# A change to a kernel

A Trainium2 kernel in raw Bass. Each change is traced through the code before it is run; then its result is given, and at the end why.

## The inputs

From the reference program:

~~~python
kernel_name = 'mk_recurrent_d2_jaxref_r8_7eb036'
~~~

The reference program's inputs, by name, type and shape:

~~~text
L0_attn_x: float32 [32, 256, 128]
L0_attn_Wq: float32 [128, 128]
L0_attn_Wk: float32 [128, 128]
L0_attn_Wv: float32 [128, 128]
L0_attn_Wo: float32 [128, 128]
L0_ffn_centroids: float32 [8, 128]
L0_ffn_ln_g: float32 [8, 128]
L0_ffn_ln_b: float32 [8, 128]
L0_ffn_W1: float32 [8, 128, 512]
L0_ffn_b1: float32 [8, 512]
L0_ffn_W2: float32 [8, 512, 128]
L0_ffn_b2: float32 [8, 128]
L1_attn_w_r: float32 [128, 128]
L1_attn_w_k: float32 [128, 128]
L1_attn_w_v: float32 [128, 128]
L1_attn_w_g: float32 [128, 128]
L1_attn_w_o: float32 [128, 128]
L1_attn_time_maa_k: float32 [128]
L1_attn_time_maa_v: float32 [128]
L1_attn_time_maa_r: float32 [128]
L1_attn_time_maa_g: float32 [128]
L1_attn_time_decay: float32 [16]
L1_attn_time_faaaa: float32 [16]
L1_attn_ln_g: float32 [128]
L1_attn_ln_b: float32 [128]
L1_ffn_gate_w: float32 [128, 8]
L1_ffn_gate_b: float32 [8]
L1_ffn_w1: float32 [8, 128, 512]
L1_ffn_b1: float32 [8, 512]
L1_ffn_w2: float32 [8, 512, 128]
L1_ffn_b2: float32 [8, 128]
~~~

## The kernel

This version passes the check below. Parts that the changes do not touch are left out, as marked.

~~~python
from collections import namedtuple
from contextlib import ExitStack
import concourse.bass as bass
from concourse import mybir
ALU = mybir.AluOpType
ACT = mybir.ActivationFunctionType
F32 = mybir.dt.float32
I32 = mybir.dt.int32
U32 = mybir.dt.uint32
AX = mybir.AxisListType
P = 128
B, L, D = 32, 256, 128
TOK = B * L
# ... lines 14 to 17 left out
E, F = 8, 512
FC = F // P
HEADS, HN = 16, 8
SLOT = 256
HALVES = SLOT // P
CHOICES = (1, 2)
WHOLE = tuple(TOK * c // SLOT - 1 for c in CHOICES)
SINGLES = E + 1
FIRST_SINGLE, PERIOD = 7, (4, 8)
TILES = tuple(n + SINGLES for n in WHOLE)
# ... lines 28 to 34 stand in the diff
YB = 4
PT, PAIRS = 2 * GT, G // 2
GOT_BEFORE = 16 * PAIRS // YB
# ... lines 38 to 41 left out
HUGE = 3.0e38
ENGINES = 5
WB = 4
# ... lines 45 to 51 stand in the diff
REGION = TOK + SLOT
REGION_BLOCKS = REGION // P
ROOT_AFTER = (None, None, None, 2, 6)
# ... lines 55 to 58 left out
C_B1 = (0, E * FC)
C_LNG = 2 * E * FC
# ... lines 61 to 65 left out
class Steps:
    def __init__(self, sem, per=0):
        self.sem, self.per, self.base, self.n = sem, per, 0, 0
    def at(self, i):
        assert self.n in (0, self.per), (self.n, self.per)
        self.base, self.n = i * self.per, 0
    def one(self):
        self.n += 1
        return 1
    def all(self):
        return self.base + self.n
# ... lines 77 to 86 stand in the diff
    return table[:, first:first + n * SINGLES].rearrange("p (a b) -> p a b", b=n)[:, :, n - 1]
def of_whole(table, numbers, la):
    n = PERIOD[la]
    first = FIRST_SINGLE + 1 - n
    pieces = [(table[:, 0:first], numbers[:, 0:first])] if first else []
    return pieces + [(table[:, first:first + n * SINGLES].rearrange("p (a b) -> p a b", b=n)[:, :, 0:n - 1],
                      numbers[:, first:first + (n - 1) * SINGLES].rearrange("p (a b) -> p a b", b=n - 1))]
def program(nc, a, out):
    with ExitStack() as ctx:
        def sb(name, shape, dt=F32):
            return ctx.enter_context(nc.sbuf_tensor(name, shape, dt))
        def sem(name):
            return ctx.enter_context(nc.semaphore(name))
        X = sb("X", [P, NT, D])
        XN_ROWS = sb("XN_ROWS", [P, NT, ROW])
        XN, TAG = XN_ROWS[:, :, 0:D], XN_ROWS[:, :, D:ROW]
        S = sb("S", [P, NT, D])
        XN2 = sb("XN2", [P, NT, D])
        KV = [XN2[:, par * NT // 2:(par + 1) * NT // 2, :].rearrange("p a b -> p (a b)") for par in range(2)]
        TOEP = sb("TOEP", [P, HEADS, 2 * P])
        COLS = sb("COLS", [P, P])
        IDENT = sb("IDENT", [P, P])
        UPPER = sb("UPPER", [P, P])
        ONES = sb("ONES", [P, P])
        BLOCK = sb("BLOCK", [P, D + HEADS])
        ZERO4 = sb("ZERO4", [P, 1])
# ... lines 113 to 119 stand in the diff
        TU = sb("TU", [P, HEADS])
        LW = sb("LW", [P, HEADS])
        WVM = sb("WVM", [P, HEADS])
        GB = sb("GB", [P, E])
        GWT = sb("GWT", [P, E])
        WA = sb("WA", [P, 4, D])
        WT = sb("WT", [P, 5, D])
        B2 = sb("B2", [P, E, D])
        MX = sb("MX", [P, 2, NT])
        IDX = sb("IDX", [P, NT])
        CNT = sb("CNT", [P, 5, E])
        TE = sb("TE", [P, MAXT], I32)
        TEF = sb("TEF", [P, MAXT])
        TR = sb("TR", [P, MAXT], I32)
# ... lines 134 to 136 left out
        WTS = sb("WTS", [P, 3, NT])
        ARENA = sb("ARENA", [P, WORDS])
        def carve(space=None, begin=0):
            space = ARENA if space is None else space
            at, words = [begin], space.shape[-1]
            def take(*shape):
                n = 1
                for s in shape:
                    n *= s
                v = space[:, at[0]:at[0] + n]
                at[0] += n
                assert at[0] <= words, at[0]
                if len(shape) == 2:
                    v = v.rearrange("p (a b) -> p a b", a=shape[0])
                if len(shape) == 3:
                    v = v.rearrange("p (a b c) -> p a b c", a=shape[0], b=shape[1])
                return v
            return take
# ... lines 155 to 161 stand in the diff
        passed = sem("passed")
        td_in = sem("td_in")
        cols_in = sem("cols_in")
        params_in = sem("params_in")
        wa_in = sem("wa_in")
        wv_meaned = sem("wv_meaned")
        b2_in = sem("b2_in")
        rows_zeroed = sem("rows_zeroed")
        consts_made = sem("consts_made")
        pool_steps = sem("pool_steps")
        cols_turned = sem("cols_turned")
        cols_kept = sem("cols_kept")
        zero_filled = [sem(f"zero_filled{i}") for i in range(2)]
        ranks_kept = sem("ranks_kept")
        slots_made = sem("slots_made")
        tiles_made = sem("tiles_made")
        singles_made = sem("singles_made")
        lw_made = sem("lw_made")
        exp_made = sem("exp_made")
        toep_cut = sem("toep_cut")
        x_in = [sem(f"x_in{i}") for i in range(4)]
        empty_made = sem("empty_made")
        expo_made = sem("expo_made")
        tails_filled = sem("tails_filled")
        counts_made = sem("counts_made")
        out_done = sem("out_done")
        def some(layer, names):
            names = names.split()
            return namedtuple("Sems", names)(*(sem(f"{n}_{layer}") for n in names))
# ... lines 191 to 193 left out
        D0 = some("d0", "sent0 sent1")
        E0 = some("e0", "scaled summed")
        table_steps = sem("table_steps")
# ... lines 197 to 204 stand in the diff
        CB = [some(la, "u_steps u_made silu_made post_steps x_made") for la in range(2)]
        AT = some("a0", "turned xt_made qkv_made ek_made eq_made v_made phi_steps phi_made "
                        "aug_made masked num_made out_steps out_made o_turned ot_kept s_made s_kept")
# ... lines 208 to 210 left out
        def rounds(eng, first, count, body, ways=2, turns=1):
            with eng.Fori(0, count // (ways * turns)) as it:
# ... lines 213 to 221 stand in the diff
        def arrive(sp):
            sp.sem_inc(phase_done, 1)
        def barrier(eng, n):
            eng.drain().then_inc(phase_done, 1)
            eng.wait_ge(phase_done, ENGINES * n)
        def row(arr, g, j):
            return arr[:, bass.ds(g * GT + j, 1), :].rearrange("p a d -> p (a d)")
        def grp(arr, g):
            return arr[:, bass.ds(g * GT, GT), :]
        t1 = carve(XN2[:].rearrange("p a d -> p (a d)"))
        EMPTY = t1(FILL * ROW)
        TAIL = t1(E, 2, ROW)
# ... lines 234 to 263 left out
        A_XT = [t3(GT, P) for _ in range(LEAD)]
# ... lines 265 to 267 left out
        A_KF = [t3(GT, D) for _ in range(2)]
        A_VA = [t3(GT, D + HEADS) for _ in range(2)]
        A_QF = [t3(GW) for _ in range(2)]
# ... lines 271 to 273 left out
        A_OT = t3(GW)
        A_ND = PS[:, 5:7, :].rearrange("p b (j c) -> p (b j) c", j=2)
# ... lines 276 to 284 stand in the diff
        F_Y = [t4(HALVES, D) for _ in range(2)]
        F_PAR = [t4(FC + 2) for _ in range(2)]
        F_B2 = [t4(D) for _ in range(2)]
        F_Z = [t4(HALVES, D) for _ in range(2)]
        F_U = [t4(HALVES, D) for _ in range(2)]
        t7 = carve()
        M_Y = [t7(PT, D) for _ in range(PAIRS)]
        M_T = [t7(PT, P) for _ in range(2)]
        M_ST = [t7(PT, 6) for _ in range(4)]
        M_SM = [t7(9, PT) for _ in range(4)]
        t5 = carve()
        C_Y = [t5(2 * GT, D) for _ in range(YB)]
        C_G = [t5(GT, D) for _ in range(2)]
# ... lines 298 to 314 left out
        def load_b2(sp, la):
            src = a[f"L{la}_ffn_b2"].rearrange("(o e) d -> o (e d)", o=1).to_broadcast([P, E * D])
            sp.dma_start(B2[:].rearrange("p e d -> p (e d)"), src).then_inc(b2_in, 16)
        def load_hidden(sp, la, e, q):
            w1 = a["L1_ffn_w1" if la else "L0_ffn_W1"]
            sp.dma_start(F_W1[q], w1.rearrange("e d f -> d e f")[:, bass.ds(e, 1), :]
                         .rearrange("p e f -> p (e f)")).then_inc(w_in[q], 16)
        def load_result(sp, la, e, q):
            w2 = a["L1_ffn_w2" if la else "L0_ffn_W2"]
# ... lines 324 to 330 stand in the diff
            def load(i, par, use):
                hold(sp, RW.turned, i + 1)
                sp.dma_start(R_XS[par], grp(XN, i)).then_inc((RW.xs_in0, RW.xs_in1)[par], 16)
            for i in range(2):
# ... lines 335 to 350 stand in the diff
                else:
                    hold(sp, f.xf_made, t + CREDIT - WB + 1)
                load_rows(sp, la, t, q)
                sp.wait_ge(f.h_made, t + CREDIT - WB + 1)
# ... lines 355 to 370 stand in the diff
                sp.wait_ge((f.y_out0, f.y_out1)[t % 2], stored(la, t))
        def sp_fetch_y(sp):
            def fetch(g):
# ... lines 374 to 376 left out
                for i in range(CHOICES[1]):
                    rows = ybuf[i * TOK:(i + 1) * TOK, :].rearrange("(i p j) d -> p i j d", p=P, j=PT)
                    sp.dma_start(C_Y[q][:, i * GT:(i + 1) * GT, :],
                                 rows[:, g // 2, g % 2 * GT:(g % 2 + 1) * GT, :]).then_inc(got[q], 16)
            def store(g):
# ... lines 382 to 399 left out
        def pool_dispatch(pool):
# ... lines 401 to 409 left out
            def cut_heads(heads):
                for h in heads:
                    pool.wait_ge(exp_made, h + 1)
                    d = TOEP[:, h, 0:P]
                    pool.affine_select(out=d, in_=d, compare_op=ALU.is_ge, fill=0.0, base=-1,
                                       pattern=[[1, P]], channel_multiplier=-1).then_inc(toep_cut, 1)
# ... lines 416 to 423 left out
        def pe_norm(pe):
            s = LNS
            def turn(i):
                pe.wait_ge(s.xn_made, i + 1)
                if i >= 2:
                    pe.wait_ge(s.xt_made, i - 1)
                for j in range(PT):
                    last = pe.transpose(PS[:, 2 * (i % 2) + j // GT, j % GT * P:(j % GT + 1) * P],
                                        XN[:, i * PT + j, :], IDENT[:])
                last.then_inc(s.xn_turned, 1)
# ... lines 434 to 452 left out
        def pe_linear_attention(pe):
            def turn(g):
                pe.wait_ge(N0.xn_made, g + 1)
                if g >= LEAD:
                    pe.wait_ge(N0.lg_kept, g)
                for j in range(GT):
                    last = pe.transpose(PS[:, TURN_BANKS[g], j * P:(j + 1) * P], XN[:, g * GT + j, :], IDENT[:])
                last.then_inc(AT.turned, 1)
            def ranks(p, bank):
                pe.wait_ge(N0.onehot_made, p + 1)
                at = PS[:, bank, P // 2:P]
# ... lines 464 to 522 left out
            def body(g):
                par = g % 2
                if g + 1 < G:
                    project(g + 1)
                if g == 0:
                    pe.wait_ge(N0.lg_kept, LEAD)
                sums(g, par)
                if g > 0:
                    turn_back(g - 1)
                if g + LEAD < G:
                    turn(g + LEAD)
                if g == G - 3:
                    totals()
                apply(g, par)
                if g > 0:
                    final(g - 1)
                if g + LEAD < G:
                    logits(g + LEAD)
# ... lines 541 to 555 left out
        def pe_experts(pe, la, last_turn=None, last_final=None):
            f, n = FF[la], TILES[la]
# ... lines 558 to 560 left out
            loads = LOADS_BEFORE[la]
            def turn(t, q, use):
                par = q % 2
                if la == 0:
                    pe.wait_ge(E0.scaled, t + 1)
                else:
# ... lines 567 to 573 stand in the diff
                par = q % 2
# ... lines 575 to 581 stand in the diff
                last.then_inc(f.h_made, 1)
            def result(t, q, use):
# ... lines 584 to 600 stand in the diff
            turn(1, 1, 0)
            if la:
                pe.wait_ge(RW.s_kept, CREDIT + G - 1)
            hidden(0, 0, 0)
            if la:
                last_turn()
                turn(2, 2, 0)
# ... lines 608 to 617 stand in the diff
            def turn(g, par, use):
                pe.wait_ge(xs_in[par], 16 * (use + 1))
                pe.wait_ge(RW.xt_made, g)
                if not (isinstance(g, int) and g < 2):
                    pe.wait_ge(RW.g_kept, g - 1)
                for j in range(GT):
                    last = pe.transpose(PS[:, 0, j * P:(j + 1) * P], R_XS[par][:, j, :], IDENT[:])
                last.then_inc(RW.turned, 1)
            def project_kvr(g, first=False):
# ... lines 627 to 629 left out
                if not first:
# ... lines 631 to 640 left out
            def project_g(g):
                pe.wait_ge(RW.xt_made, g + 2 if not isinstance(g, int) or g + 2 <= G else G)
# ... lines 643 to 668 left out
            def turn_back(g):
                pe.wait_ge(RW.yn_made, g + 1)
                pe.wait_ge(RW.yg_made, g)
                pe.wait_ge(RW.k_kept, g + 3 if not isinstance(g, int) or g + 3 <= G else G)
                pe.wait_ge(RW.kv_added, g + 3 if not isinstance(g, int) or g + 3 <= G else G)
# ... lines 674 to 676 left out
            def final(g):
                pe.wait_ge(RW.yg_made, g + 1)
                pe.wait_ge(RW.v_kept, g + 4 if not isinstance(g, int) or g + 4 <= G else G)
# ... lines 680 to 683 left out
            def body(g, par, use, has=(1, 1, 1, 1)):
                chunk(g, par, 0)
                if not has[1]:
                    pe.wait_ge(ranks_kept, 1)
                chunk(g, par, 1)
                if has[2]:
                    project_kvr(g + 1, not has[0])
                chunk(g, par, 2)
                if has[0]:
                    final(g - 2)
                if has[3]:
                    turn(g + 2, par, use + 1)
                chunk(g, par, 3)
                if has[2]:
                    project_g(g + 1)
                if has[1]:
                    turn_back(g - 1)
# ... lines 701 to 714 left out
        def act_merge(act):
# ... lines 716 to 719 left out
            def apply(i):
                act.wait_ge(s.rs_made, i + 1)
                for j in range(PT):
                    last = nc.scalar.activation(XN[:, i * PT + j, :], X[:, i * PT + j, :], ACT.Identity,
                                                scale=M_SM[i % 4][:, 7, j:j + 1], bias=M_SM[i % 4][:, 8, j:j + 1])
# ... lines 725 to 740 left out
        def act_linear_attention(act):
# ... lines 742 to 782 left out
            def decays(heads):
                act.wait_ge(lw_made, 2)
                act.wait_ge(expo_made, 1)
                for h in heads:
                    nc.scalar.activation(TOEP[:, h, :], EXPO, ACT.Exp, scale=LW[:, h:h + 1]).then_inc(exp_made, 1)
            def body(g):
                if g + 1 < G:
                    exps(g + 1, (g + 1) % 2)
                if g > 0:
                    keep_out(g - 1)
                if g + LEAD < G:
                    keep_turned(g + LEAD)
                if g > 0:
                    keep_s(g - 1)
                if g + LEAD + 1 < G:
                    normalize(g + LEAD + 1)
                if g + LEAD < G:
                    keep_logits(g + LEAD)
                for b in range(3, len(BATCHES)):
                    if g == ROOT_AFTER[b]:
                        root(b)
                if 2 <= g < 10:
                    decays(range(2 * (g - 2), 2 * (g - 1)))
# ... lines 806 to 824 left out
            for g in range(G):
                body(g)
            keep_out(G - 1)
            keep_s(G - 1)
        def act_experts(act, la, func, last_affine=None, last_keep=None):
            f = FF[la]
            act.sem_inc(f.hid_made, CREDIT)
# ... lines 832 to 843 stand in the diff
                for c in range(FC):
                    last = nc.scalar.activation(
                        F_H[par][:, c, 0:n], PS[:, 2 + 2 * par + c // 2, (c % 2) * SLOT:(c % 2) * SLOT + n],
                        func, bias=F_PAR[par][:, c:c + 1])
# ... lines 848 to 875 stand in the diff
                act.wait_ge(got[q], GOT_BEFORE + 16 * CHOICES[1] * (use + 1))
                act.wait_ge(b.u_made, g + CREDIT - 1)
                for j in range(GT):
                    last = nc.scalar.activation(PS[:, q % 2, j * D:(j + 1) * D], C_Y[q][:, j, :], ACT.Identity,
                                                scale=WTS[:, 0, bass.ds(g * GT + j, 1)])
                last.then_inc(w0_made, 1)
            def silu(g, par):
                act.wait_ge(b.u_made, g + CREDIT + 1)
                act.wait_ge(b.post_steps, g + CREDIT - 1)
                nc.scalar.activation(PS[:, C_SILU + par, :], PS[:, C_TOTAL + par, :], ACT.Silu).then_inc(b.silu_made, 1)
            def body(g, q, use):
                first_choice(g, q, use)
                silu(g - 1, (q - 1) % 2)
# ... lines 889 to 897 left out
        def act_recurrence(act):
# ... lines 899 to 940 left out
            def body(g, par, use, has=(1, 1, 1, 1)):
                if has[1]:
                    squares(g - 1, 1 - par)
                if has[2]:
                    keep_kvr(g + 1, 1 - par)
                if has[1]:
                    roots(g - 1)
                if has[0]:
                    keep_s(g - 2)
                if has[3]:
                    keep_turned(g + 2, par)
                if has[1]:
                    affine(g - 1)
                if has[2]:
                    gates(g + 1, 1 - par, not has[1])
# ... lines 956 to 965 left out
        def variance_stages(v, s, k, st, sm):
            def sums():
                v.wait_ge(s.ln_steps, k.all())
                v.tensor_tensor(sm[:, 0, :], st[:, :, 1], st[:, :, 4], ALU.add).then_inc(s.ln_steps, k.one())
                v.tensor_tensor(sm[:, 1, :], st[:, :, 1], st[:, :, 4], ALU.subtract)
                v.tensor_tensor(sm[:, 2, :], st[:, :, 2], st[:, :, 5], ALU.add).then_inc(s.ln_steps, k.one())
            def squares():
                v.wait_ge(s.ln_steps, k.all())
                v.scalar_tensor_tensor(out=sm[:, 3, :], in0=sm[:, 1, :], scalar=D / 4.0, in1=sm[:, 1, :],
                                       op0=ALU.mult, op1=ALU.mult).then_inc(s.ln_steps, k.one())
                v.tensor_scalar(sm[:, 0, :], sm[:, 0, :], 0.5, None, ALU.mult).then_inc(s.ln_steps, k.one())
            def both():
                v.wait_ge(s.ln_steps, k.all())
                v.tensor_tensor(sm[:, 4, :], sm[:, 2, :], sm[:, 3, :], ALU.add).then_inc(s.ln_steps, k.one())
# ... lines 980 to 984 left out
        def dve_norm(v):
# ... lines 986 to 992 left out
            def variances(b):
# ... lines 994 to 1001 left out
                v.tensor_tensor(sm[2], st[:, :, 2], st[:, :, 5], ALU.add).then_inc(s.ln_steps, k.one())
                v.wait_ge(s.ln_steps, k.all())
                v.scalar_tensor_tensor(out=sm[3], in0=sm[1], scalar=D / 4.0, in1=sm[1], op0=ALU.mult, op1=ALU.mult)
                v.tensor_scalar(sm[MEAN], sm[0], 0.5, None, ALU.mult).then_inc(s.ln_steps, k.one())
                v.wait_ge(s.ln_steps, k.all())
                v.tensor_tensor(sm[4], sm[2], sm[3], ALU.add).then_inc(s.ln_steps, k.one())
                v.wait_ge(s.ln_steps, k.all())
                v.tensor_scalar(sm[1], sm[4], LN_EPS / D, LN_EPS * LN_EPS, ALU.mult, ALU.add)
                v.tensor_scalar(sm[VAR], sm[4], 1.0 / D, LN_EPS, ALU.mult, ALU.add).then_inc(s.rt_steps, kr.one())
# ... lines 1011 to 1013 left out
            def scales(b):
# ... lines 1015 to 1017 left out
                v.reciprocal(N_SM[:, RS:RS + 2, tiles], N_SM[:, SD:SD + 2, tiles]).then_inc(s.rt_steps, kr.one())
# ... lines 1019 to 1023 left out
            def step(ins):
                ins.then_inc(s.rt_steps, kr.one())
                v.wait_ge(s.rt_steps, kr.all())
            def choose(p):
                tiles = slice(p * PT, (p + 1) * PT)
                lg, eq, code = D_LG[:, tiles, :], D_EQ[:, tiles, :], D_CODE[:, tiles, :]
                best, first = MX[:, 0, tiles], IDX[:, tiles]
# ... lines 1031 to 1089 left out
        def dve_merge(v, choose):
# ... lines 1091 to 1098 left out
            def moments(i):
# ... lines 1100 to 1103 left out
                last.then_inc(s.ln_steps, k.one())
# ... lines 1105 to 1114 left out
            def logits(i):
                v.wait_ge(s.logits_made, i + 1)
                v.tensor_tensor(pair(LG, i), PS[:, 4 + i % 2, 0:PT * E].rearrange("p (t e) -> p t e", e=E),
                                GB[:].unsqueeze(1).to_broadcast([P, PT, E]), ALU.add).then_inc(s.lg_kept, 1)
# ... lines 1119 to 1135 left out
        def dve_route(v):
            c, r = CHOICES[1], RT
            k = Steps(r.rt_steps)
            def step(ins):
                ins.then_inc(r.rt_steps, k.one())
                v.wait_ge(r.rt_steps, k.all())
            def choose(first, n):
# ... lines 1143 to 1145 left out
                for i in range(c):
                    at = IDX if i else TAG[:, :, 1]
# ... lines 1148 to 1212 left out
        def dve_linear_attention(v):
            kp, ko = Steps(AT.phi_steps, 2), Steps(AT.out_steps, 2)
            stats, variances, scales, choose, count, slots, begins, tiles = dve_norm(v)
            def phi(g, par):
# ... lines 1217 to 1219 left out
                v.tensor_scalar(A_E, A_E, 1.0, None, ALU.min).then_inc(AT.phi_steps, kp.one())
                v.wait_ge(AT.eq_made, g + 1)
                v.tensor_scalar(A_E2, A_E2, 1.0, None, ALU.min).then_inc(AT.phi_steps, kp.one())
# ... lines 1223 to 1234 left out
            def divide(g):
                ko.at(g)
                v.wait_ge(AT.num_made, g + 1)
                v.tensor_scalar(A_DD, A_DEN, DEN_EPS, None, ALU.add).then_inc(AT.out_steps, ko.one())
                v.wait_ge(AT.out_steps, ko.all())
                v.reciprocal(A_DD, A_DD).then_inc(AT.out_steps, ko.one())
# ... lines 1241 to 1245 left out
            def body(g):
                for b in range(3, len(BATCHES)):
                    if g == ROOT_AFTER[b] + 1:
                        scales(b)
                mask(g)
                if g + 1 < G:
                    phi(g + 1, (g + 1) % 2)
                if g % 2 == 0:
                    if g < G - 2:
                        slots(g // 2)
                else:
                    if g < G - 3:
                        count((g + 1) // 2)
                    if g == G - 3:
                        slots(PAIRS - 1)
                if g == G - 1:
                    begins()
                divide(g)
                if g == G - 1:
                    tiles()
                if g % 2 == 0 and g // 2 + 1 < PAIRS:
                    choose(g // 2 + 1)
                    if g == G - 4:
                        count(PAIRS - 1)
                for i in STATS_IN.get(g, ()):
                    last = stats(i)
                    if i + 1 == BATCHES[batch_of(i)][1]:
                        last.then_inc(N0.ln_steps, 1)
                        variances(batch_of(i))
                if 8 <= g < 12:
                    for h in range(4 * (g - 8), 4 * (g - 7)):
                        v.wait_ge(toep_cut, h + 1)
                        v.scalar_tensor_tensor(out=TOEP[:, h, 0:P], in0=IDENT[:], scalar=TU[:, h:h + 1],
                                               in1=TOEP[:, h, 0:P], op0=ALU.mult, op1=ALU.add)
# ... lines 1280 to 1304 left out
        def dve_experts(v, la, last_normalize=None, last_gate=None):
# ... lines 1306 to 1308 left out
            def table(ins):
                ins.then_inc(table_steps, ks.one())
                v.wait_ge(table_steps, ks.all())
            def ends():
                base = 2.0 * WHOLE[la]
# ... lines 1314 to 1344 left out
            def singles():
                tef = of_singles(TEF, la)
                v.tensor_reduce(H_PART[:, 0, 0:SINGLES], H_PAST, AX.X, ALU.add)
                table(v.tensor_scalar(tef, H_TE, float(E - 1), None, ALU.min))
                v.tensor_copy(of_singles(TE, la), tef)
                table(v.scalar_tensor_tensor(out=H_PART[:, 1, 0:SINGLES], in0=ITILE[:, 0:SINGLES], scalar=2.0 * WHOLE[la],
                                             in1=H_PART[:, 0, 0:SINGLES], op0=ALU.add, op1=ALU.add))
                v.tensor_copy(of_singles(TR, la), H_PART[:, 1, 0:SINGLES]).then_inc(singles_made, 1)
            kd = Steps(f.dst_steps, 3 if la else 1)
            v.sem_inc(f.xf_made, CREDIT)
            v.sem_inc(f.y_kept, CREDIT)
            if la == 0:
                v.sem_inc(E0.summed, CREDIT)
# ... lines 1358 to 1387 stand in the diff
                    v.tensor_copy(F_PAR[par][:, FC + 1:FC + 2], COLS[:, bass.ds(e + C_LNB, 1)])
                v.tensor_copy(F_PAR[par][:, 0:FC], COLS[:, bass.ds(e * FC + C_B1[la], FC)]
                              ).then_inc(f.par_made, 1)
                destinations(t, q, use)
# ... lines 1392 to 1398 stand in the diff
                                    ALU.mult, ALU.add).then_inc(f.xf_made, 1)
                else:
                    v.tensor_copy(xf, ps).then_inc(f.xf_made, 1)
# ... lines 1402 to 1412 stand in the diff
                    return
                hold(v, f.y_kept, t + 1)
                v.tensor_copy(F_B2[par], b2.rearrange("p e d -> p (e d)")).then_inc(f.b2_made, 1)
            def result(t, q, use):
                par = q % 2
# ... lines 1418 to 1426 stand in the diff
                    return
# ... lines 1428 to 1436 stand in the diff
                if t == 2:
                    past()
                if t == 3:
                    singles()
            if la:
                hold(v, tiles_made, 1)
                chosen = [inputs(0, 0, 0)]
                last_normalize()
                chosen.append(inputs(1, 1, 0))
                last_gate()
            else:
# ... lines 1448 to 1456 stand in the diff
            v.sem_inc(b.post_steps, CREDIT)
            def total(g, q):
                par = q % 2
                v.wait_ge(w0_made, g + 1)
                v.wait_ge(b.silu_made, g - 1 if not isinstance(g, int) else max(g - 1, 0))
                for j in range(GT):
                    y = slice(j * D, (j + 1) * D)
                    last = v.scalar_tensor_tensor(out=PS[:, C_TOTAL + par, y], in0=C_Y[q][:, GT + j, :],
                                                  scalar=WTS[:, 1, bass.ds(g * GT + j, 1)], in1=PS[:, par, y],
# ... lines 1466 to 1473 left out
            def body(g, q, use):
                total(g, q)
                gated(g - 1, (q - 1) % 2)
# ... lines 1477 to 1488 left out
        def dve_recurrence(v, route):
# ... lines 1490 to 1541 left out
            def inverses(g):
                kc.at(g)
                v.wait_ge(RW.sd_made, g + 1)
                v.wait_ge(RW.r_kept, g + 3 if not isinstance(g, int) or g + 3 <= G else G)
                v.reciprocal(PS[:, 3, 0:64], R_SM[:, 2, :]).then_inc(RW.gn_steps, kc.one())
            def normalize(g, par):
                v.wait_ge(RW.gn_steps, kc.all())
                v.tensor_tensor(R_YN.rearrange("p t (h m) -> p h t m", m=HN),
                                R_Y[par].rearrange("p (h t m) -> p h t m", t=GT, m=HN),
                                PS[:, 3, 0:64].rearrange("p (h t) -> p h t", t=GT).unsqueeze(3)
                                .to_broadcast([P, HEADS, GT, HN]), ALU.mult).then_inc(RW.yn_made, 1)
            def last_normalize():
# ... lines 1554 to 1557 left out
                v.tensor_tensor(R_YN.rearrange("p t (h m) -> p h t m", m=HN),
                                R_Y[(G - 1) % 2].rearrange("p (h t m) -> p h t m", t=GT, m=HN),
                                inv.rearrange("p (h t) -> p h t", t=GT).unsqueeze(3)
                                .to_broadcast([P, HEADS, GT, HN]), ALU.mult).then_inc(RW.yn_made, 1)
# ... lines 1562 to 1570 left out
            def body(g, par, use, has=(1, 1, 1, 1)):
                before, other = has[1], 1 - par
                if has[2]:
                    mixes(g + 1, other)
                products(g, par, 0)
                total(g, par, 0)
                products(g, par, 1)
                if before:
                    sum_squares(g - 1)
                total(g, par, 1)
                products(g, par, 2)
                if has[2]:
                    last_products(g + 1, other)
                if before:
                    inverses(g - 1)
                total(g, par, 2)
                if before:
                    normalize(g - 1, other)
                products(g, par, 3)
                total(g, par, 3)
                if before:
                    gate(g - 1, other)
                if has[3]:
                    differences(g + 2, par)
                if isinstance(g, int) and g == 1:
                    route.tiles()
# ... lines 1597 to 1610 left out
        def _(sp):
            row = lambda n: a[n].rearrange("(o d) -> o d", o=1)
            sp.dma_start(TD[:], row("L1_attn_time_decay").to_broadcast([P, HEADS])).then_inc(td_in, 16)
# ... lines 1614 to 1634 left out
            sp.dma_start(GB[:], row("L1_ffn_gate_b").to_broadcast([P, E])).then_inc(params_in, 16)
            sp.dma_start(TU[:], row("L1_attn_time_faaaa").to_broadcast([P, HEADS])).then_inc(params_in, 16)
# ... lines 1637 to 1684 left out
        def _(pool):
            k = Steps(pool_steps)
            def made(ins):
                ins.then_inc(pool_steps, k.one())
                pool.wait_ge(pool_steps, k.all())
            made(pool.memset(TAIL, 0.0))
            made(pool.memset(ONES[:], 1.0))
            made(pool.affine_select(out=IDENT[:], in_=ONES[:], compare_op=ALU.is_equal, fill=0.0, base=0,
                                    pattern=[[1, P]], channel_multiplier=-1))
            made(pool.affine_select(out=UPPER[:], in_=ONES[:], compare_op=ALU.is_gt, fill=0.0, base=0,
                                    pattern=[[1, P]], channel_multiplier=-1))
            bv = BLOCK[:, 0:D].rearrange("p (h n) -> p h n", n=HN)
            ov = ONES[:].rearrange("p (h n) -> p h n", n=HN)
            made(pool.affine_select(out=bv, in_=ov, compare_op=ALU.is_ge, fill=0.0, base=0,
                                    pattern=[[-HN, HEADS], [0, HN]], channel_multiplier=1))
            made(pool.affine_select(out=bv, in_=bv, compare_op=ALU.is_ge, fill=0.0, base=HN - 1,
                                    pattern=[[HN, HEADS], [0, HN]], channel_multiplier=-1))
            made(pool.affine_select(out=BLOCK[:, D:D + HEADS], in_=ONES[:, 0:HEADS], compare_op=ALU.is_ge, fill=0.0,
                                    base=0, pattern=[[-HN, HEADS]], channel_multiplier=1))
            made(pool.affine_select(out=BLOCK[:, D:D + HEADS], in_=BLOCK[:, D:D + HEADS], compare_op=ALU.is_ge,
                                    fill=0.0, base=HN - 1, pattern=[[HN, HEADS]], channel_multiplier=-1))
# ... lines 1706 to 1712 stand in the diff
            made(pool.iota(TAG[:, :, 0].rearrange("p (i j) -> p i j", j=PT), [[P * PT, PAIRS], [1, PT]], base=0,
                           channel_multiplier=PT, allow_small_or_imprecise_dtypes=True))
            for i, eps in enumerate((LN_EPS, DEN_EPS, GN_EPS)):
                made(pool.memset(EPSC[:, i:i + 1], eps))
            pool.memset(ZERO4[:], 0.0).then_inc(consts_made, 1)
            made(pool.iota(TAIL[:, :, :, D], [[SLOT, E], [1, 2]], base=NO_TOKEN + P * FILL, channel_multiplier=2,
                           allow_small_or_imprecise_dtypes=True))
            pool.wait_ge(rows_zeroed, 2)
            pool.iota(EMPTY.rearrange("p (r w) -> p r w", w=ROW)[:, :, D], [[1, FILL]], base=NO_TOKEN,
                      channel_multiplier=FILL, allow_small_or_imprecise_dtypes=True).then_inc(empty_made, 1)
            made(pool.iota(EXPO, [[1, 2 * P]], base=-1, channel_multiplier=-1,
                           allow_small_or_imprecise_dtypes=True))
            pool.affine_select(out=EXPO, in_=EXPO, compare_op=ALU.is_ge, fill=0.0, base=-1,
                               pattern=[[1, 2 * P]], channel_multiplier=-1).then_inc(expo_made, 1)
# ... lines 1727 to 1730 left out
            def kv_products(g, par):
# ... lines 1732 to 1734 left out
                for c in range(3):
# ... lines 1736 to 1738 left out
                    pool.tensor_tensor(
                        KV[par].rearrange("p (a m n) -> p a m n", n=HN, m=HN)[:, of_heads, :, :],
                        k.unsqueeze(2).to_broadcast([P, HEADS, HN, HN]),
                        vals.unsqueeze(3).to_broadcast([P, HEADS, HN, HN]), ALU.mult).then_inc(RW.kv_made, 1)
# ... lines 1743 to 1762 left out
        def _(pe):
# ... lines 1764 to 1773 left out
        def _(act):
# ... lines 1775 to 1784 left out
        def _(v):
# ... lines 1786 to 1822 left out
~~~

## The check

Each version is built for the chip and then run in the instruction-level simulator with its race detector on. The run must end, and the outputs must be finite and agree with the reference within bounds. A version can fail by a data race, a semaphore race, a deadlock, NaN or inf, wrong values, a read of memory that it has not written, or a refusal by the build. The simulator fills memory that was never written with NaN and refuses most reads of bytes that still belong to an earlier tile.

## Change 1, to the kernel above

~~~diff
--- before.py
+++ after.py
@@ -28,7 +28,7 @@
 MAXT = max(TILES)
 THR = TOK // SLOT
 ROW = D + 2
-NO_TOKEN = 2 * TOK + SINGLES * P
+NO_TOKEN = 2 * TOK + 2 * SINGLES * P
 FILL = 16
 FILL_ROWS = -(-(2 * WHOLE[1] + SINGLES + E) // FILL) * FILL * P
 FILLS = FILL_ROWS // (P * FILL)
@@ -45,7 +45,7 @@
 COL_PARAMS = 16 * 11
 PARAMS = 16 * 8
 WA_PARAMS = 16 * 4
-LOADS_BEFORE = ((0,) * WB, tuple((TILES[0] + WB - 1 - q) // WB for q in range(WB)))
+LOADS_BEFORE = ((0,) * 2 * WB, tuple((TILES[0] + WB - 1 - q) // WB for q in range(WB)) * 2)
 CREDIT = 2
 LEAD = 4
 BATCHES = ((0, 1), (1, 3), (3, 8), (8, 12), (12, 16))
@@ -77,10 +77,20 @@
 def single(la, t):
     n = t - FIRST_SINGLE
     return n // PERIOD[la] if n >= 0 and n % PERIOD[la] == 0 else None
-def blocks(la, t):
-    return HALVES if single(la, t) is None else 1
+def blocks(la, t, q):
+    if isinstance(t, int):
+        return HALVES if single(la, t) is None else 1
+    return 1 if q == PERIOD[la] - 1 else HALVES
 def stored(la, t):
-    return 16 * sum(blocks(la, u) for u in range(t % 2, t + 1, 2))
+    return 16 * sum(blocks(la, u, u % PERIOD[la]) for u in range(t % 2, t + 1, 2))
+def stored_at(la, t, q, use, back):
+    if isinstance(t, int):
+        return stored(la, t - back)
+    like, n = q + 2 * PERIOD[la], PERIOD[la]
+    each = (stored(la, like + n - back) - stored(la, like - back)) * WB // n
+    return use * each + stored(la, like - back) - like // WB * each
+def near(la, t, q, use, by):
+    return t + by, (q + by) % PERIOD[la], use + (q % WB + by) // WB
 def of_singles(table, la):
     n = PERIOD[la]
     first = FIRST_SINGLE + 1 - n
@@ -113,7 +123,7 @@
         EPSC = sb("EPSC", [P, 3])
         IE8 = sb("IE8", [P, E])
         ITHR = sb("ITHR", [P, 2, THR])
-        NO_ROW = sb("NO_ROW", [P, SINGLES])
+        NO_ROW = sb("NO_ROW", [P, 2 * SINGLES])
         ITILE = sb("ITILE", [P, MAXT])
         DST = sb("DST", [P, WB, HALVES], U32)
         TD = sb("TD", [P, HEADS])
@@ -155,7 +165,7 @@
         PS = ctx.enter_context(nc.psum_tensor("PS", [P, 8, 512], F32))
         disp = [nc.dram_tensor("disp0", (E * REGION + P * FILL, ROW), F32, kind="Internal").ap(),
                 nc.dram_tensor("disp1", (FILL_ROWS, ROW), F32, kind="Internal").ap()]
-        ybuf = nc.dram_tensor("ybuf", (3 * TOK + SINGLES * P + P * FILL, D), F32, kind="Internal").ap()
+        ybuf = nc.dram_tensor("ybuf", (3 * TOK + 2 * SINGLES * P + P * FILL, D), F32, kind="Internal").ap()
         x_dram = a["L0_attn_x"].rearrange("b (h p) d -> p (b h) d", p=P)
         out_dram = out.rearrange("b (h p) d -> p (b h) d", p=P)
         phase_done = sem("phase_done")
@@ -197,8 +207,8 @@
         w0_made = sem("w0_made")
         RT = some(1, "rt_steps onehot_made ranks_made w_exp")
         SC = some(1, "sent0 sent1")
-        w_in = [sem(f"w_in{q}") for q in range(WB)]
-        rows_in = [sem(f"rows_in{q}") for q in range(WB)]
+        w_in = [sem(f"w_in{q}") for q in range(WB)] * 2
+        rows_in = [sem(f"rows_in{q}") for q in range(WB)] * 2
         got = [sem(f"got{q}") for q in range(YB)]
         FF = [some(la, "turned xf_made h_made "
                        "hid_made y_made dst_steps b2_made par_made y_kept y_out0 y_out1") for la in range(2)]
@@ -213,9 +223,16 @@
                 for u in range(ways * turns):
                     q = (first + u) % ways
                     body(it * (ways * turns) + (first + u), q, it * turns + (first + u) // ways)
-        def each_tile(first, end, body):
-            for t in range(first, end):
-                body(t, t % WB, t // WB)
+        def tile_rounds(eng, la, first, end, body):
+            n, start, stop = PERIOD[la], first, TILES[la] - 2
+            while start < WB + 2 or (stop - start) % n:
+                body(start, start % n, start // WB)
+                start += 1
+            with eng.Fori(0, (stop - start) // n) as it:
+                for u in range(start, start + n):
+                    body(it * n + u, u % n, it * (n // WB) + u // WB)
+            for t in range(stop, end):
+                body(t, t % n, t // WB)
         def hold(eng, s, value):
             eng.wait_ge(s, value)
             eng.sem_inc(passed, 1)
@@ -276,9 +293,9 @@
         A_NUM, A_DEN = A_ND[:, :, 0:D], A_ND[:, :, D:D + HEADS]
         t4 = carve()
         t8 = carve(KV[0])
-        F_W1 = [t8(F) for _ in range(WB)]
-        F_W2 = [t8(FC, D) for _ in range(WB)]
-        F_D = [t4(HALVES, ROW) for _ in range(WB)]
+        F_W1 = [t8(F) for _ in range(WB)] * 2
+        F_W2 = [t8(FC, D) for _ in range(WB)] * 2
+        F_D = [t4(HALVES, ROW) for _ in range(WB)] * 2
         F_C = [t4(HALVES) for _ in range(2)]
         F_X = [t4(SLOT) for _ in range(2)]
         F_H = [t4(FC, SLOT) for _ in range(2)]
@@ -324,7 +341,7 @@
             sp.dma_start(F_W2[q], w2.rearrange("e (c p) d -> p (e c) d", p=P)
                          [:, bass.ds(e * FC, FC), :]).then_inc(w_in[q], 16)
         def first_weights(sp, la, t):
-            e = sp.value_load(TE[0:1, t:t + 1], min_val=0, max_val=E - 1)
+            e = sp.value_load(TE[0:1, bass.ds(t, 1)], min_val=0, max_val=E - 1)
             load_hidden(sp, la, e, t)
             load_result(sp, la, e, t)
         def sp_recurrence(sp):
@@ -335,16 +352,16 @@
                 load(i, i, 0)
             rounds(sp, 2, G - 2, load)
         def load_rows(sp, la, t, q):
-            n = blocks(la, t)
-            at = sp.value_load(TR[0:1, t:t + 1], min_val=0, max_val=disp[la].shape[0] // P - n)
+            n = blocks(la, t, q)
+            at = sp.value_load(TR[0:1, bass.ds(t, 1)], min_val=0, max_val=disp[la].shape[0] // P - n)
             sp.dma_start(F_D[q][:, 0:n, :], disp[la].rearrange("(t p) d -> p t d", p=P)
                          [:, bass.ds(at, n), :]).then_inc(rows_in[q], 16)
         def sp_experts(sp, la):
             f = FF[la]
             def load(t, q, use):
-                if t == FIRST_SINGLE:
+                if blocks(la, t, q) == 1:
                     hold(sp, singles_made, la + 1)
-                e = sp.value_load(TE[0:1, t:t + 1], min_val=0, max_val=E - 1)
+                e = sp.value_load(TE[0:1, bass.ds(t, 1)], min_val=0, max_val=E - 1)
                 if la == 0:
                     hold(sp, E0.scaled, t - WB + 1)
                     hold(sp, f.b2_made, t - WB + 1)
@@ -355,16 +372,16 @@
                 load_hidden(sp, la, e, q)
                 sp.wait_ge(f.y_made, t + CREDIT - WB + 1)
                 load_result(sp, la, e, q)
-            each_tile(WB, TILES[la], load)
+            tile_rounds(sp, la, WB, TILES[la], load)
         def pool_store_y(pool, la):
             f = FF[la]
             def store(t, q, use):
                 hold(pool, f.y_kept, t + CREDIT + 1)
-                for h in range(blocks(la, t)):
+                for h in range(blocks(la, t, q)):
                     pool.indirect_dma_start(
-                        out=ybuf, out_offset=bass.IndirectOffsetOnAxis(ap=DST[:, q, h:h + 1], axis=0),
+                        out=ybuf, out_offset=bass.IndirectOffsetOnAxis(ap=DST[:, q % WB, h:h + 1], axis=0),
                         in_=F_Y[q % 2][:, h, :], in_offset=None).then_inc((f.y_out0, f.y_out1)[q % 2], 16)
-            each_tile(0, TILES[la], store)
+            tile_rounds(pool, la, 0, TILES[la], store)
         def all_stored(sp, la):
             f = FF[la]
             for t in (TILES[la] - 2, TILES[la] - 1):
@@ -567,7 +584,7 @@
                     pe.wait_ge(rows_in[q], 16 * (loads[q] + use + 1))
                 pe.wait_ge(f.xf_made, t + 1)
                 rows = F_D[q][:, :, 0:D] if la else F_Z[par]
-                for h in range(blocks(la, t)):
+                for h in range(blocks(la, t, q)):
                     last = pe.transpose(PS[:, par, h * P:(h + 1) * P], rows[:, h, :], IDENT[:])
                 last.then_inc(f.turned, 1)
             def hidden(t, q, use):
@@ -575,7 +592,7 @@
                 pe.wait_ge(w_in[q], 32 * (loads[q] + use + 1))
                 pe.wait_ge(f.xf_made, t + CREDIT + 1)
                 pe.wait_ge(f.hid_made, t + 1)
-                n = blocks(la, t) * P
+                n = blocks(la, t, q) * P
                 for c in range(FC):
                     last = pe.matmul(PS[:, 2 + 2 * par + c // 2, (c % 2) * SLOT:(c % 2) * SLOT + n],
                                      F_W1[q][:, c * P:(c + 1) * P], F_X[par][:, 0:n], start=True, stop=True)
@@ -584,17 +601,17 @@
                 par = q % 2
                 pe.wait_ge(f.hid_made, t + CREDIT + 1)
                 pe.wait_ge(f.y_kept if la else E0.summed, t + 1)
-                if la and t == 1:
+                if la and isinstance(t, int) and t == 1:
                     pe.wait_ge(RW.s_kept, CREDIT + G)
-                for h in range(blocks(la, t)):
+                for h in range(blocks(la, t, q)):
                     for c in range(FC):
                         last = pe.matmul(PS[:, 6 + par, h * D:(h + 1) * D], F_H[par][:, c, h * P:(h + 1) * P],
                                          F_W2[q][:, c, :], start=(c == 0), stop=(c == FC - 1))
                 last.then_inc(f.y_made, 1)
             def body(t, q, use):
-                turn(t + 1, (q + 1) % WB, use + (q + 1) // WB)
+                turn(*near(la, t, q, use, 1))
                 hidden(t, q, use)
-                result(t - 1, (q - 1) % WB, use + (q - 1) // WB)
+                result(*near(la, t, q, use, -1))
             if la:
                 pe.wait_ge(RW.g_kept, G)
             turn(0, 0, 0)
@@ -608,10 +625,10 @@
                 hidden(1, 1, 0)
                 last_final()
                 result(0, 0, 0)
-            each_tile(1 + la, n - 1, body)
-            hidden(n - 1, (n - 1) % WB, (n - 1) // WB)
+            tile_rounds(pe, la, 1 + la, n - 1, body)
+            hidden(n - 1, (n - 1) % PERIOD[la], (n - 1) // WB)
             for t in (n - 2, n - 1):
-                result(t, t % WB, t // WB)
+                result(t, t % PERIOD[la], t // WB)
         def pe_recurrence(pe):
             xs_in = (RW.xs_in0, RW.xs_in1)
             pe.sem_inc(RW.turned, CREDIT)
@@ -832,12 +849,12 @@
             def scale(t, q, use):
                 act.wait_ge(rows_in[q], 16 * (use + 1))
                 act.wait_ge(f.turned, t + 1)
-                for h in range(blocks(la, t)):
+                for h in range(blocks(la, t, q)):
                     last = nc.scalar.activation(F_Z[q % 2][:, h, :], F_D[q][:, h, 0:D], ACT.Identity,
                                                 scale=F_D[q][:, h, D + 1:D + 2])
                 last.then_inc(E0.scaled, 1)
             def hidden(t, q):
-                par, n = q % 2, blocks(la, t) * P
+                par, n = q % 2, blocks(la, t, q) * P
                 act.wait_ge(f.h_made, t + CREDIT + 1)
                 act.wait_ge(f.par_made, t + 1)
                 act.wait_ge(f.y_made, t + 1)
@@ -848,28 +865,28 @@
                 last.then_inc(f.hid_made, 1)
             def silu(t, q):
                 act.wait_ge(E0.summed, t + CREDIT + 1)
-                y = F_Y[q % 2][:, 0:blocks(la, t), :]
+                y = F_Y[q % 2][:, 0:blocks(la, t, q), :]
                 nc.scalar.activation(y, y, ACT.Silu).then_inc(f.y_kept, 1)
             def both(t, q, use):
-                scale(t + 2, (q + 2) % WB, use + (q + 2) // WB)
+                scale(*near(la, t, q, use, 2))
                 hidden(t, q)
-                silu(t - 1, (q - 1) % WB)
+                silu(*near(la, t, q, use, -1)[0:2])
             if la:
                 hidden(0, 0)
                 last_affine()
                 hidden(1, 1)
                 last_keep()
-                each_tile(2, TILES[la], lambda t, q, use: hidden(t, q))
+                tile_rounds(act, la, 2, TILES[la], lambda t, q, use: hidden(t, q))
                 return
             n = TILES[0]
             for t in range(3):
                 scale(t, t, 0)
             hidden(0, 0)
-            each_tile(1, n - 2, both)
+            tile_rounds(act, la, 1, n - 2, both)
             for t in (n - 2, n - 1):
-                hidden(t, t % WB)
-                silu(t - 1, (t - 1) % WB)
-            silu(n - 1, (n - 1) % WB)
+                hidden(t, t % PERIOD[la])
+                silu(t - 1, (t - 1) % PERIOD[la])
+            silu(n - 1, (n - 1) % PERIOD[la])
         def act_combine(act):
             b = CB[1]
             def first_choice(g, q, use):
@@ -1358,30 +1375,30 @@
             def destinations(t, q, use):
                 kd.at(t)
                 v.wait_ge(rows_in[q], 16 * (LOADS_BEFORE[la][q] + use + 1))
-                if t >= WB:
-                    v.wait_ge((f.y_out0, f.y_out1)[q % 2], stored(la, t - WB))
-                m = blocks(la, t)
+                if not (isinstance(t, int) and t < WB):
+                    v.wait_ge((f.y_out0, f.y_out1)[q % 2], stored_at(la, t, q, use, WB))
+                m = blocks(la, t, q)
                 number, first = F_D[q][:, 0:m, D], F_D[q][:, 0:m, D + 1]
                 if la == 0:
-                    v.tensor_copy(DST[:, q, 0:m], number).then_inc(f.dst_steps, kd.one())
+                    v.tensor_copy(DST[:, q % WB, 0:m], number).then_inc(f.dst_steps, kd.one())
                     return
                 c = F_C[q % 2][:, 0:m]
-                v.tensor_tensor(c, first, TEF[:, t:t + 1].to_broadcast([P, m]), ALU.not_equal
+                v.tensor_tensor(c, first, TEF[:, bass.ds(t, 1)].to_broadcast([P, m]), ALU.not_equal
                                 ).then_inc(f.dst_steps, kd.one())
                 v.wait_ge(f.dst_steps, kd.all())
                 v.scalar_tensor_tensor(out=c, in0=c, scalar=float(TOK), in1=number, op0=ALU.mult, op1=ALU.add
                                        ).then_inc(f.dst_steps, kd.one())
                 v.wait_ge(f.dst_steps, kd.all())
                 if m == HALVES:
-                    v.tensor_copy(DST[:, q, :], c).then_inc(f.dst_steps, kd.one())
+                    v.tensor_copy(DST[:, q % WB, :], c).then_inc(f.dst_steps, kd.one())
                     return
-                v.tensor_tensor(DST[:, q, 0:m], c, NO_ROW[:, single(la, t):single(la, t) + 1], ALU.min
+                v.tensor_tensor(DST[:, q % WB, 0:m], c, NO_ROW[:, bass.ds(use, 1)], ALU.min
                                 ).then_inc(f.dst_steps, kd.one())
             def inputs(t, q, use):
                 par = q % 2
-                if t == FIRST_SINGLE:
+                if blocks(la, t, q) == 1:
                     hold(v, singles_made, la + 1)
-                e = v.value_load(TE[0:1, t:t + 1], min_val=0, max_val=E - 1)
+                e = v.value_load(TE[0:1, bass.ds(t, 1)], min_val=0, max_val=E - 1)
                 hold(v, f.hid_made, t + 1)
                 if la == 0:
                     v.tensor_copy(F_PAR[par][:, FC:FC + 1], COLS[:, bass.ds(e + C_LNG, 1)])
@@ -1392,7 +1409,7 @@
                 v.wait_ge(f.turned, t + CREDIT + 1)
                 v.wait_ge(f.h_made, t + 1)
                 v.wait_ge(f.par_made, t + 1)
-                n = blocks(la, t) * P
+                n = blocks(la, t, q) * P
                 ps, xf = PS[:, par, 0:n], F_X[par][:, 0:n]
                 if la == 0:
                     v.tensor_scalar(xf, ps, F_PAR[par][:, FC:FC + 1], F_PAR[par][:, FC + 1:FC + 2],
@@ -1402,11 +1419,11 @@
                 return e
             def out_bias(e, t, q):
                 par = q % 2
-                if t == 0:
+                if isinstance(t, int) and t == 0:
                     v.wait_ge(b2_in, 16 * (la + 1))
                 b2 = B2[:, bass.ds(e, 1), :]
                 if la == 0:
-                    m = blocks(la, t)
+                    m = blocks(la, t, q)
                     hold(v, E0.summed, t + 1)
                     v.tensor_tensor(F_U[par][:, 0:m, :], F_D[q][:, 0:m, 0:D], b2.to_broadcast([P, m, D]), ALU.add
                                     ).then_inc(f.b2_made, 1)
@@ -1418,9 +1435,9 @@
                 v.wait_ge(f.y_made, t + CREDIT + 1)
                 v.wait_ge(f.b2_made, t + 1)
                 v.wait_ge(f.dst_steps, kd.per * (t + 1))
-                if t >= 2:
-                    v.wait_ge((f.y_out0, f.y_out1)[par], stored(la, t - 2))
-                m = blocks(la, t)
+                if not (isinstance(t, int) and t < 2):
+                    v.wait_ge((f.y_out0, f.y_out1)[par], stored_at(la, t, q, use, 2))
+                m = blocks(la, t, q)
                 ps, y = PS[:, 6 + par, 0:m * D].rearrange("p (h d) -> p h d", d=D), F_Y[par][:, 0:m, :]
                 if la == 0:
                     v.tensor_tensor(y, ps, F_U[par][:, 0:m, :], ALU.add).then_inc(E0.summed, 1)
@@ -1428,9 +1445,11 @@
                 v.tensor_tensor(y, ps, F_B2[par].unsqueeze(1).to_broadcast([P, m, D]), ALU.add
                                 ).then_inc(f.y_kept, 1)
             def body(t, q, use):
-                e = inputs(t + 1, (q + 1) % WB, use + (q + 1) // WB)
-                result(t - 1, (q - 1) % WB, use + (q - 1) // WB)
-                out_bias(e, t + 1, (q + 1) % WB)
+                e = inputs(*near(la, t, q, use, 1))
+                result(*near(la, t, q, use, -1))
+                out_bias(e, *near(la, t, q, use, 1)[0:2])
+                if not isinstance(t, int):
+                    return
                 if t == 1:
                     ends()
                     rows_of()
@@ -1448,9 +1467,9 @@
                 chosen = [inputs(t, t, 0) for t in range(2)]
             for t in range(2):
                 out_bias(chosen[t], t, t)
-            each_tile(1, n - 1, body)
+            tile_rounds(v, la, 1, n - 1, body)
             for t in (n - 2, n - 1):
-                result(t, t % WB, t // WB)
+                result(t, t % PERIOD[la], t // WB)
         def dve_combine(v):
             b = CB[1]
             v.sem_inc(b.u_made, CREDIT)
@@ -1706,7 +1725,7 @@
             made(pool.iota(IE8[:], [[1, E]], base=E, channel_multiplier=0, allow_small_or_imprecise_dtypes=True))
             made(pool.iota(ITHR[:], [[P, 2], [SLOT, THR]], base=0, channel_multiplier=0,
                            allow_small_or_imprecise_dtypes=True))
-            made(pool.iota(NO_ROW[:], [[P, SINGLES]], base=2 * TOK, channel_multiplier=1,
+            made(pool.iota(NO_ROW[:], [[P, 2 * SINGLES]], base=2 * TOK, channel_multiplier=1,
                            allow_small_or_imprecise_dtypes=True))
             made(pool.iota(ITILE[:], [[1, MAXT]], base=0, channel_multiplier=0,
                            allow_small_or_imprecise_dtypes=True))
~~~

### Trace

1. Hunks in order.
- `NO_TOKEN` and `ybuf` grow by `SINGLES * P` rows.
- `LOADS_BEFORE` rows become 8 entries long.
- `blocks` takes `q`; `stored_at` and `near` are new.
- `NO_ROW` has 18 columns instead of 9.
- `w_in`, `rows_in`, `F_W1`, `F_W2`, `F_D` become lists repeated twice over the same four objects.
- `each_tile` becomes `tile_rounds`, with an `eng.Fori`.
- SP loads, Pool stores, PE, ACT and DVE expert bodies use `q` modulo `PERIOD[la]`; `TE`, `TR`, `TEF`, `NO_ROW` are read through `bass.ds`; `DST` is indexed by `q % WB`.
- The `singles_made` hold moves to every single tile.
- DVE waits use `stored_at`; the table work in `body` runs only for integer `t`.
- The `NO_ROW` iota widens.

2. Constants. TOK = 8192, SLOT = 256, so WHOLE = (31, 63) and TILES = (40, 72). Singles are t = 7, 11, ..., 39 in layer 0 and 7, 15, ..., 71 in layer 1, nine each. `(0,) * 2 * WB` is eight zeros. The layer 1 tuple is (43 - q)//4 = 10 for q = 0..3, repeated, so eight tens.

3. Does `tile_rounds` cover each tile once? Layer 0: stop = 38, n = 4. All callers start at 0, 1, 2 or 4. Start climbs to 6, where 32 % 4 = 0. The loop has 8 trips with u = 6..9: trip 0 gives t = 6..9, trip 4 gives 22..25, trip 7 gives 34..37. Then `range(38, end)` follows. Layer 1: stop = 70, n = 8, 64 % 8 = 0, 8 trips with u = 6..13, covering 6..69. For ACT in layer 0 the end is 38, so the tail is empty, and the explicit code does 38 and 39. Coverage is exact.

4. Is `use` equal to t // 4 inside the loop? Layer 0: `it * 1 + u // 4`, with t = 4it + u. Layer 1: `it * 2 + u // 4`, with t = 8it + u. Both match. In `near`, layer 1, q = 7, by = 1 gives q = 0, use + (3+1)//4 = use + 1: t = 7 has use 1, t = 8 has use 2. For q = 0, by = -1 it gives q = 7 and use - 1. For q = 4, by = -1: q%WB = 0, use - 1, and t = 12 (3) to 11 (2) agrees. Layer 0 with by = 2, q = 2: q = 0, use + 1, t = 6 to 8, right.

5. Is symbolic `blocks` right for tiles below 7? Symbolic t comes from u >= 6, offset by -1 to +2, so the smallest is 5. In layer 0, q = 3 first appears symbolically at t = 7, which is a single, while t = 3 is an integer and returns HALVES. The largest symbolic tile is ACT's 37 + 2 = 39, q = 3, a single. In layer 1, q = 7 is t = 7, 15, ..., 63; the last single, 71, is an integer. All engines therefore agree on n and m for a tile.

6. Does `stored_at` match the Pool stores? Layer 0, odd: each = (2 + 1) * 16 = 48; even: 64.
- t = 5, back 2: like = 9, stored(7) = 112, minus 48 = 64 = stored(3).
- t = 7, back 4: like = 11, stored(7) - 48 = 64 = stored(3).
- t = 6, back 2: like = 10, stored(8) = 160, minus 64 = 96 = stored(4).

Layer 1, odd: difference over 8 tiles is 112, each = 56; even: 128 and 64.
- t = 5, back 2: like = 21, stored(19) = 288; use 1 against 5, minus 4*56 = 224, gives 64 = stored(3).
- t = 7, back 2: stored(21) = 320 - 224 = 96 = stored(5).
- t = 9, back 2: like = 17, use 2 against 4: stored(15) = 224 - 112 = 112 = stored(7).
- t = 65, q = 1, use 16, back 2: 224 + 12*56 = 896. Directly, odd tiles 1..63 are 32 with 8 singles: 56 * 16 = 896.

The waits equal the old integers, so neither an early reuse of `F_Y` or `DST` nor a wait that cannot be met appears.

7. Buffer slots. `F_D[q]` and `w_in[q]` for q = 4..7 are the same objects as 0..3, so slot = t % 4 as before. `DST[:, q % WB, ...]` is used by both DVE writer and Pool reader. Parities use `q % 2`, valid because both periods are even. `rows_in` waits are 16*(10 + use + 1) in layer 1; at t = 6, use = 1 gives 192, the twelfth load of that slot, right.

8. Step accounting. `kd.at(t)` sets base = 3t symbolically; each layer 1 tile adds three steps on both the HALVES path and the single path. Layer 0 adds one. `v.wait_ge(f.dst_steps, kd.per * (t + 1))` matches. `at` is called before any `all`, so no stale base from a loop is used.

9. `NO_ROW` index. Singles in layer 1 have use = 1, 3, ..., 17. Column 17 is inside `[P, 2 * SINGLES]`, which is 18, and columns are distinct. The values lie in 16384 .. 16384 + 2303 = 18687; `NO_TOKEN` = 16384 + 2304 = 18688. So `ALU.min` keeps real rows below 16384 and replaces empties without meeting whole-tile empties. The `ybuf` top is 3*TOK + 2304 + 2048, and the largest filler number plus TOK is one below that. For layer 0 the TAIL numbers reach 18688 + 2048 + 2047 = 22783, inside. All integers are far below 2^24, so fp32 holds them. The left-out lines that fill `disp` use `NO_TOKEN` by name or are not visible.

10. Could the repeated `singles_made` hold hang? SP at t = 7 waits for `la + 1`, raised in DVE's integer body t = 3, which stays outside the loop (integers 1..5). DVE at t = 3 needs inputs for tile 4, which SP loads before tile 7. Later holds ask for a value already met. The table work for t = 1, 2, 3 is still reached: `if not isinstance(t, int): return` skips only loop bodies.

11. Table reads. `TE[0:1, bass.ds(t, 1)]` in the DVE loop reaches at most t + 1 = 70 < 72. The single entries are written before `singles_made`, which SP and DVE wait on in the same tile. `e` is loaded in `inputs` and consumed by `out_bias` in the same body call, so nothing crosses a trip. `TEF[:, bass.ds(t, 1)]` keeps the [P, 1] shape before the broadcast. Whether the builder takes a register-addressed `value_load` is not stated in the Trainium skill; `bass.ds` with loop expressions already addresses `WTS` and `XN` operands, though not a `value_load`. That remains a residual build risk.

12. Space and operands. `NO_ROW` adds 36 bytes per partition; the total cannot be formed because `WORDS` is left out. The `min` operands have equal [P, 1] shapes, m being 1 there. PE's `isinstance(t, int) and t == 1` still adds the `s_kept` wait for result(1), issued from integer body t = 2.

13. Weighing. The riskiest new access is DVE's reuse of `F_Y` and `DST` against Pool's stores inside a loop; `stored_at` closes it with values identical to the unrolled ones. The riskiest builder matter is the dynamic `value_load` and register use in the loops. No fault is visible in the printed lines, so the forecast is a pass.

Verdict before the run: it passes the check (chance of passing: 82 in 100).

### Result

The version passed the check.

## Why change 1 passed

A near version read memory that it had not written, or went out of bounds:

~~~text
RuntimeError: Attempt to read data for sbuf tensor TE (id: 35) accessed memory that's uninitialized
~~~

From that version to this one:

~~~diff
--- before.py
+++ after.py
@@ -360,5 +360,5 @@
             f = FF[la]
             def load(t, q, use):
-                if isinstance(t, int) and t == FIRST_SINGLE:
+                if blocks(la, t, q) == 1:
                     hold(sp, singles_made, la + 1)
                 e = sp.value_load(TE[0:1, bass.ds(t, 1)], min_val=0, max_val=E - 1)
@@ -1397,5 +1397,5 @@
             def inputs(t, q, use):
                 par = q % 2
-                if isinstance(t, int) and t == FIRST_SINGLE:
+                if blocks(la, t, q) == 1:
                     hold(v, singles_made, la + 1)
                 e = v.value_load(TE[0:1, bass.ds(t, 1)], min_val=0, max_val=E - 1)
~~~

The weak place is SP's early read of a single tile's expert number. `tile_rounds` climbs only to `start` = 6, so tile 7 is reached with a loop expression as `t`. In `load`, the test `blocks(la, t, q) == 1` then uses `q == PERIOD[la] - 1`: q is 3 in layer 0 and 7 in layer 1. It issues `hold(sp, singles_made, la + 1)` before the `value_load` of `TE`.

The near version asked `isinstance(t, int) and t == FIRST_SINGLE`, false for every symbolic tile and for the later integer singles, so neither engine emitted the hold. SP's `value_load` stands ahead of the tile's other holds. Its last wait in layer 0's tile 6 is `y_made` at 5, meaning result(2). PE issues result(2) after hidden(3), whose `xf_made` wait of 6 needs DVE's inputs(3), issued in body 2; its own `E0.summed` wait of 3 needs only DVE's result(0), from body 1. `singles()` runs in body 3. SP could therefore read an unwritten `TE` entry. The message names `TE` but no engine or entry; SP at tile 7 is the likely reader. DVE issues that read only in body 6, after its own `singles()`.

In the earlier unrolled kernel, `t == FIRST_SINGLE` was protection enough because `t` was always an integer. The rule comes from the code and the message: a cross-engine read of `TE` needs the wait in emitted code.

On a chip. No chip run of this version is shown, and a pass in the simulator leaves that open.

The trace in hindsight. The forecast was right. Step 11 decided it, with "written before `singles_made`, which SP and DVE wait on in the same tile", backed by step 5 (symbolic q identifies singles) and step 10 (the producer sits in integer body 3, so the repeated hold can be met). Recounted: `stored_at` gives 64, 96, 112 and 896; `NO_TOKEN` is 18688; `NO_ROW` has 18 columns. Step 13 ranked `F_Y` and `DST` reuse as riskiest, while the near version broke at the `TE` read. The pass settles the doubt about a register-addressed `value_load` for the build and simulator. Steps 9 and 12 left the filling of `disp` and the space total to lines not printed.

To carry over. When an unrolled loop becomes a runtime loop, check every wait guarded by a test on the loop index: a test such as `isinstance(t, int) and t == FIRST_SINGLE` emits nothing once that tile falls inside the loop, so make the guard hold for symbolic indices or move the wait ahead of the loop, for instance, and keep it before the first read.
